# A change to a kernel

A Trainium2 kernel in raw Bass. Each change is traced through the code before it is run; then its result is given, and at the end why.

## The inputs

The reference program's inputs, by name, type and shape:

~~~text
x: float32 [32, 64, 1024]
cond_128: float32 [32, 128]
fside_S_0: float32 [64]
L0_cond_weight: float32 [64, 16, 9]
L0_cond_c_weight: float32 [64, 128]
L0_ffn_weight: float32 [1024, 1024]
L0_ffn_bias: float32 [1024]
L0_ffn_s_in2: float32 [1]
~~~

## The kernel

This version passes the check below. Lines that stand in the diff are not repeated here, as marked.

~~~python
from contextlib import ExitStack
import concourse.bass as bass
from concourse import mybir
ALU = mybir.AluOpType
ACT = mybir.ActivationFunctionType
AXX = mybir.AxisListType.X
F32 = mybir.dt.float32
BF16 = mybir.dt.bfloat16
U32 = mybir.dt.uint32
U16 = mybir.dt.uint16
P = 128
BANK = 512
F8_MAX = 448.0
F4_MAX = 6.0
QB = 16
# ... lines 16 to 22 stand in the diff
    CO, CG, KT = cw.shape
    D = cond.shape[1]
    N = w.shape[0]
    G = S // CG
    PAD = KT // 2
    R = 8
    NK = P // B
    LK = L // NK
    HALO = LK + 2 * PAD
    NWIN = LK // R + 1
    PAIRS = 2 * G
    LP = LK // 2
    COLS = LP * CG
    NB = LP // QB
    SC = NB * CG
    HALF = COLS // 2
    BLK = R * CG
    PERBANK = BANK // BLK
    NT = N // P
    KTILES = L // P
    WS = NT * L // QB
# ... lines 44 to 49 stand in the diff
        def sb(name, shape, dt):
            return ctx.enter_context(nc.sbuf_tensor(name, shape, dt))
        def pb(name, shape, dt):
            return ctx.enter_context(nc.psum_tensor(name, shape, dt))
        def sem(name):
            return ctx.enter_context(nc.semaphore(name))
        ident = sb("ident", [P, P], F32)
        ident16 = sb("ident16", [P, P], BF16)
        ones = sb("ones", [P, B], F32)
        cond_in = sb("cond_in", [B, D], F32)
# ... lines 60 to 66 stand in the diff
        offs16 = sb("offs16", [3 * B, CO], BF16)
        offs_hi = sb("offs_hi", [B, 2, CO], BF16)
        spread = sb("spread", [3 * B, NK, B], BF16)
        toep = sb("toep", [P, G, 2, R, CG], F32)
        s2x = sb("s2x", [P, 1], F32)
        s2w = sb("s2w", [P, 1], F32)
        per6 = sb("per6", [P, 2], F32)
        rec_s2 = sb("rec_s2", [P, 2], F32)
        rec_up = sb("rec_up", [P, 2], F32)
        undo = sb("undo", [P, 1], F32)
        peak1 = sb("peak1", [P, 1], F32)
# ... lines 78 to 88 stand in the diff
        sk = sb("sk", [P, WS], F32)
        st, sm = sv, se
        sf_x = [sb(f"sf_x{i}", [P, SC], BF16) for i in range(2)]
# ... lines 92 to 102 stand in the diff
        wq_t = sb("wq_t", [P, KTILES, N], BF16)
        rows = [w_in[:, i, :] for i in range(RES)]
        zsum = pb("zsum", [P, 4, BANK], F32)
        turn = [pb(f"turn{i}", [P, BANK], F32) for i in range(2)]
        ffn = [pb(f"ffn{i}", [P, BANK], F32) for i in range(2)]
        made = sem("made")
# ... lines 109 to 115 stand in the diff
        taps_cut = sem("taps_cut")
        turned = sem("turned")
        cleared = sem("cleared")
        windows_cut = sem("windows_cut")
        offs_step = sem("offs_step")
# ... lines 121 to 158 stand in the diff
            sp.dma_start(cond_in[:], cond).then_inc(small_in, 16)
            sp.dma_start(ccw_in[:], ccw).then_inc(small_in, 16)
            sp.dma_start(fside_in[:], fside.rearrange("(a n) -> a n", a=1)).then_inc(small_in, 16)
            sp.dma_start(s2x[:], s_in2.rearrange("(a n) -> a n", a=1).broadcast_to([P, 1])).then_inc(small_in, 16)
# ... lines 163 to 198 stand in the diff
        def _(pool):
            nc.gpsimd.memset(ident[:], 1.0).then_inc(made, 1)
# ... lines 201 to 212 stand in the diff
            pool.wait_ge(w_peak1, 1)
            nc.gpsimd.partition_all_reduce(peak_all[:], peak1[:], P, bass.bass_isa.ReduceOp.max).then_inc(w_peak_all, 1)
            pool.wait_ge(bias_in, 16)
            for n in range(G * AT):
                pool.wait_ge(rows_in[n % RES], 16 * NK * (n // RES + 1))
                nc.gpsimd.tensor_tensor(rows[n % RES], rows[n % RES], bias_b[:], ALU.add).then_inc(biased, 1)
        @block.tensor
        def _(pe):
            step = [0]
            def turn_bank():
                n = step[0]
                step[0] += 1
                if n >= 2:
                    pe.wait_ge(cleared, n - 1)
                return turn[n % 2]
            def windows(g):
                for s in range(XT_STEPS):
                    t = turn_bank()
                    for i, v in enumerate(range(s * PERBANK, min(NWIN, (s + 1) * PERBANK))):
                        if v % 11 == 0:
                            pe.wait_ge(windows_cut, 3 * g + v // 11 + 1)
                        last = nc.tensor.transpose(t[:, i * P:(i + 1) * P],
                                                   xwin[:, v].rearrange("p c r -> p (c r)"), ident[:])
# ... lines 236 to 250 stand in the diff
                        nc.tensor.matmul(z[:, (t - 1) * BLK:(t + 1) * BLK], xcol[:, b0 + t, :], tp,
                                         start=False, stop=False)
# ... lines 253 to 285 stand in the diff
            nc.tensor.transpose(t[:, B:B + CO], ccw_in[:], ident[0:CO, 0:CO]).then_inc(turned, 1)
            pe.wait_ge(taps_cut, 2 * R)
            for part in range(2):
                t = turn_bank()
                for r in range(R):
                    u = (part + 1) * R - r - 1
                    last = nc.tensor.transpose(t[:, r * CO:(r + 1) * CO], cw_win[:, u].rearrange("p c r -> p (c r)"),
                                               ident[0:CO, 0:CO])
                last.then_inc(turned, 1)
# ... lines 295 to 327 stand in the diff
            def next_bank():
                n = step[0]
                step[0] += 1
# ... lines 331 to 341 stand in the diff
                    act.wait_ge(conv_done, 4 * g)
                for s in range(XT_STEPS):
                    n = min(NWIN, (s + 1) * PERBANK) - s * PERBANK
# ... lines 345 to 361 stand in the diff
            t = next_bank()
            nc.scalar.copy(cond_t[:], t[:, 0:B])
            nc.scalar.copy(ccw_t[:], t[:, B:B + CO]).then_inc(cleared, 1)
            for part in range(2):
                t = next_bank()
                dst = toep[:, :, 1 - part].rearrange("p g r o -> p r g o")
                nc.scalar.copy(dst, t[:].rearrange("p (r g o) -> p r g o", r=R, g=G)).then_inc(cleared, 1)
            t = next_bank()
            nc.scalar.copy(offs[:, 0], t[0:B, 0:CO]).then_inc(cleared, 1)
# ... lines 371 to 395 stand in the diff
                    dve.wait_ge(scale_step, s0)
                steps["scale"] += 1
                if k == 0:
                    ins = nc.vector.tensor_scalar(sv[:, :n], peaks, per6[:, which:which + 1], F8_MAX, ALU.mult, ALU.min)
                elif k == 1:
                    ins = nc.vector.tensor_scalar(se[:, :n].bitcast(U32), sv[:, :n].bitcast(U32), 0x7F800000, None,
                                                  ALU.bitwise_and)
                elif k == 2:
                    ins = nc.vector.tensor_scalar(sk[:, :n], se[:, :n], F8_NORMAL, ROUND_F8, ALU.max, ALU.mult)
                elif k == 3:
                    ins = nc.vector.tensor_tensor(st[:, :n], sv[:, :n], sk[:, :n], ALU.add)
                elif k == 4:
                    ins = nc.vector.tensor_tensor(sf, st[:, :n], sk[:, :n], ALU.subtract)
                elif k == 5:
                    ins = nc.vector.tensor_scalar(sm[:, :n], sf, F8_TINY, rec_up[:, which:which + 1], ALU.max, ALU.mult)
# ... lines 411 to 486 stand in the diff
            nc.vector.tensor_tensor(offs[:, 1], offs[:, 0], offs_hi[:, 0], ALU.subtract).then_inc(offs_step, 1)
            dve.wait_ge(offs_step, 2)
            nc.vector.tensor_copy(offs_hi[:, 1], offs[:, 1]).then_inc(offs_step, 1)
            dve.wait_ge(offs_step, 3)
            nc.vector.tensor_tensor(offs[:, 2], offs[:, 1], offs_hi[:, 1], ALU.subtract).then_inc(offs_step, 1)
            nc.vector.tensor_scalar(per6[:, 0:1], s2x[:], 1.0 / F4_MAX, None, ALU.mult).then_inc(consts, 1)
# ... lines 493 to 563 stand in the diff
    import numpy as _np
    import concourse.bacc as _bacc
    from concourse import mybir as _mybir
    from concourse.bass_utils import run_bass_kernel_spmd as _run
    nc = _bacc.Bacc("TRN2", target_bir_lowering=False, num_devices=1)
    arrays, args = {}, []
    for name in _INS:
        a = _np.ascontiguousarray(inputs[name])
        arrays[f"in_{name}_dram"] = a
        args.append(nc.dram_tensor(f"in_{name}_dram", a.shape, _mybir.dt.from_np(a.dtype), kind="ExternalInput").ap())
    for i, (shape, dtype) in enumerate(_OUTS):
        dt = _mybir.dt.from_np(_np.dtype(dtype))
        args.append(nc.dram_tensor(f"out_{i}_dram", shape, dt, kind="ExternalOutput").ap())
    adaln_ffn(nc, *args)
    r = _run(nc, [arrays], core_ids=[0])
    got = tuple(r.results[0][f"out_{i}_dram"] for i in range(len(_OUTS)))
    return got[0]
~~~

## The check

Each version is built for the chip and then run in the instruction-level simulator with its race detector on. The run must end, and the outputs must be finite and agree with the reference within bounds. A version can fail by a data race, a semaphore race, a deadlock, NaN or inf, wrong values, a read of memory that it has not written, or a refusal by the build. The simulator fills memory that was never written with NaN and refuses most reads of bytes that still belong to an earlier tile. The race detector takes semaphore waits and drains, with what follows from them, as order. Queue order serves between TensorE's matmuls and transposes, except in the row-tile case below; on another engine it does not order a compute instruction's write after an earlier compute instruction's read, whatever the distance. It also counts as data races, when nothing orders them, two engines on one PSUM bank and 32-partition quadrant, reads included; two matmuls from different row tiles of one tiling mode into one bank and quadrant; and two Pool instructions in which different Q7 cores both read or both write the same 16 partitions, the cores being counted from each operand's start partition. A wait on an engine's compute instruction covers its earlier compute instructions. Most reads of SBUF or PSUM bytes last written under another tensor's name are refused, padding included.

## Change 1, to the kernel above

~~~diff
--- before.py
+++ after.py
@@ -16,7 +16,8 @@
 F8_TINY = 2.0 ** -9
 F8_NORMAL = 2.0 ** -6
 ROUND_F8 = 1.5 * 2.0 ** 20
-ROUND_F4 = 63.0
+SQUARE = 11.76
+OFFSET = 71.5
 TIES_DOWN = 1.0 + 2.0 ** -21
 def adaln_ffn(nc: bass.Bass, x, cond, fside, cw, ccw, w, wbias, s_in2, out):
     B, S, L = x.shape
@@ -44,6 +45,7 @@
     AT = CG // NK
     XT_STEPS = (NWIN + PERBANK - 1) // PERBANK
     RES = NT
+    RING = 4
     WU = NT // 2
     assert B * NK == P and CG * R == P and LP == P and CO == S and BLK == P and N == L
     with ExitStack() as ctx:
@@ -60,7 +62,6 @@
         ccw_in = sb("ccw_in", [CO, D], F32)
         fside_in = sb("fside_in", [1, CO], F32)
         cw_pad = sb("cw_pad", [CO, CG, KT + 2 * R], F32)
-        cw_win = sb("cw_win", [CO, 2 * R, CG, R], F32)
         cond_t = sb("cond_t", [D, B], F32)
         ccw_t = sb("ccw_t", [D, CO], F32)
         offs = sb("offs", [B, 3, CO], F32)
@@ -78,11 +79,11 @@
         peak_all = sb("peak_all", [P, 1], F32)
         rec_peak = sb("rec_peak", [P, 1], F32)
         bias_b = sb("bias_b", [P, N], F32)
-        xin = [sb(f"xin{i}", [P, CG, HALO], F32) for i in range(2)]
+        xin = sb("xin", [P, CG, HALO], F32)
         xwin = sb("xwin", [P, NWIN, CG, R], F32)
         xcol = sb("xcol", [P, NWIN, P], F32)
         w_in = sb("w_in", [P, NT, L], F32)
-        peaks_x = [sb(f"peaks_x{i}", [P, SC], F32) for i in range(2)]
+        peaks_x = sb("peaks_x", [P, SC], F32)
         peaks_w = sb("peaks_w", [P, WS], F32)
         sv = sb("sv", [P, WS], F32)
         se = sb("se", [P, WS], F32)
@@ -92,11 +93,12 @@
         inv_x = sb("inv_x", [P, SC], F32)
         sf_w = sb("sf_w", [P, WS], BF16)
         inv_w = sb("inv_w", [P, WS], F32)
-        scaled = [sb(f"scaled{i}", [P, COLS], F32) for i in range(2)]
+        zs = [sb(f"zs{i}", [P, COLS], F32) for i in range(RING)]
+        cw_win = zs[RING - 1][0:CO, :].rearrange("p (u c r) -> p u c r", u=2 * R, c=CG)
+        ws = sb("ws", [P, COLS], F32)
         q_top = sb("q_top", [P, COLS], BF16)
         q_lim = sb("q_lim", [P, COLS], BF16)
         q_add = sb("q_add", [P, COLS], BF16)
-        q_sum = q_top
         q_val = sb("q_val", [P, COLS], BF16)
         coded = [sb(f"coded{i}", [P, COLS], BF16) for i in range(2)]
         xq_t = [sb(f"xq_t{i}", [P, 2, NK, CG, B], BF16) for i in range(2)]
@@ -109,7 +111,7 @@
         small_in = sem("small_in")
         bias_in = sem("bias_in")
         taps_in = sem("taps_in")
-        xin_in = [sem(f"xin_in{i}") for i in range(2)]
+        xin_in = sem("xin_in")
         w_landed = [sem(f"w_landed{i}") for i in range(NT)]
         rows_in = [sem(f"rows_in{i}") for i in range(RES)]
         rows_out = [sem(f"rows_out{i}") for i in range(RES)]
@@ -121,38 +123,55 @@
         offs_set = sem("offs_set")
         conv_done = sem("conv_done")
         ffn_done = sem("ffn_done")
+        kept = sem("kept")
         x_peak = sem("x_peak")
         w_peak = sem("w_peak")
         w_peak1 = sem("w_peak1")
         w_peak_all = sem("w_peak_all")
         consts = sem("consts")
         scale_step = sem("scale_step")
-        was_scaled = sem("was_scaled")
-        round_step = sem("round_step")
+        x_divided = sem("x_divided")
+        w_divided = sem("w_divided")
+        topped = sem("topped")
+        limited = sem("limited")
+        squared = sem("squared")
+        offset = sem("offset")
+        summed = sem("summed")
+        rounded = sem("rounded")
         x_coded = sem("x_coded")
         w_coded = sem("w_coded")
         biased = sem("biased")
         finished = sem("finished")
         x_tok = x.rearrange("b (g a q) l -> g a q b l", g=G, q=NK)
         out_tok = out.rearrange("b (g a q) l -> g a q b l", g=G, q=NK)
-        hi = [scaled[i][:, :].bitcast(U16).rearrange("p (n two) -> p n two", two=2)[:, :, 1] for i in range(2)]
-        def xstep(g):
-            return XORDER[("x", g)]
-        def qstep(i):
-            return XORDER[("q", i)]
-        order = [("x", 0)] + [("q", 0)] + [("w", j) for j in range(NT)] + [("x", 1)]
-        for i in range(2, PAIRS + 1):
-            if i % 2 and i // 2 + 1 < G:
-                order.append(("x", i // 2 + 1))
-            order.append(("q", i - 1))
-        XORDER, at = {}, 4
-        for kind, n in order:
-            XORDER[(kind, n)] = at
-            at += {"x": XT_STEPS, "q": 2, "w": 1}[kind]
-        def unit_of_x(i):
-            return i if i == 0 else i + WU
-        def conv_free(i, c):
-            return 2 * unit_of_x(i - 1) + c + 1
+        UNITS = ([("x", 0)] + [("w", m) for m in range(WU // 2)] + [("x", 1)] + [("w", m) for m in range(WU // 2, WU)]
+                 + [("x", i) for i in range(2, PAIRS)])
+        SCHEDULE = [("cut", 0), ("windows", 0), ("sums", 0), ("cut", 1), ("sums", 1), ("windows", 1), ("sums", 2),
+                    ("square", 0), ("cut", 2), ("sums", 3), ("windows", 2), ("codes", 0), ("square", 1), ("sums", 4),
+                    ("codes", 1), ("square", 2), ("codes", 2), ("cut", 3), ("square", 3), ("codes", 3)]
+        SCHEDULE += [("rows", u) for u in range(AT)]
+        SCHEDULE += [("square", 4), ("sums", 5), ("codes", 4), ("windows", 3), ("square", 5), ("codes", 5)]
+        SCHEDULE += [("rows", u) for u in range(AT, 2 * AT)]
+        SCHEDULE += [("sums", 6), ("square", 6), ("codes", 6), ("square", 7), ("codes", 7)]
+        SCHEDULE += [("rows", u) for u in range(2 * AT, 2 * AT + 2)] + [("sums", 7)]
+        SCHEDULE += [("rows", u) for u in range(2 * AT + 2, 3 * AT)]
+        SCHEDULE += [("square", 8), ("codes", 8)]
+        SCHEDULE += [("rows", u) for u in range(3 * AT, 4 * AT)]
+        SCHEDULE += [("square", 9), ("codes", 9)]
+        SCHEDULE += [("rows", u) for u in range(4 * AT, 5 * AT)]
+        SCHEDULE += [("square", 10), ("codes", 10)]
+        SCHEDULE += [("rows", u) for u in range(5 * AT, 6 * AT)]
+        SCHEDULE += [("square", 11), ("codes", 11)]
+        SCHEDULE += [("rows", u) for u in range(6 * AT, 8 * AT)]
+        FIRST, at = {}, 4
+        for kind, n in SCHEDULE:
+            FIRST[kind, n] = at
+            at += {"windows": XT_STEPS, "codes": 2}.get(kind, 0)
+        FINISH = {n: max(0, 4 * (n - 5)) for n in range(len(UNITS) + 1)}
+        def unit_of(kind, n):
+            return UNITS.index((kind, n))
+        def rows_of(u):
+            return u // (2 * AT), u // AT % 2, u % AT
         block = ctx.enter_context(nc.Block())
         @block.sync
         def _(sp):
@@ -163,36 +182,43 @@
             sp.wait_ge(made, 3)
             sp.dma_start(cw_pad[:, :, R:R + KT], cw).then_inc(taps_in, 16)
             def load_group(g):
-                if g >= 2:
-                    sp.wait_ge(windows_cut, 3 * (g - 1))
+                if g:
+                    sp.wait_ge(windows_cut, 3 * g)
                 for k in range(NK):
-                    lo, hi_ = max(0, k * LK - PAD), min(L, (k + 1) * LK + PAD)
+                    lo, end = max(0, k * LK - PAD), min(L, (k + 1) * LK + PAD)
                     at = lo - (k * LK - PAD)
-                    sp.dma_start(xin[g % 2][k * B:(k + 1) * B, :, at:at + hi_ - lo],
-                                 x[:, g * CG:(g + 1) * CG, lo:hi_]).then_inc(xin_in[g % 2], 16)
+                    sp.dma_start(xin[k * B:(k + 1) * B, :, at:at + end - lo],
+                                 x[:, g * CG:(g + 1) * CG, lo:end]).then_inc(xin_in, 16)
             def load_rows(n):
-                if n >= RES:
-                    sp.wait_ge(rows_out[n % RES], 16 * NK * (n // RES))
+                if n < RES:
+                    sp.wait_ge(w_divided, n + 1)
+                else:
+                    sp.wait_ge(rows_out[n % RES], 16 * NK)
                 for q in range(NK):
                     sp.dma_start(rows[n % RES][q * B:(q + 1) * B, :],
                                  x_tok[n // AT, n % AT, q]).then_inc(rows_in[n % RES], 16)
+            def store_rows(n):
+                g, a = n // AT, n % AT
+                sp.wait_ge(finished, g * 2 * AT + AT + a + 1)
+                for q in range(NK):
+                    sp.dma_start(out_tok[g, a, q], rows[n % RES][q * B:(q + 1) * B, :]).then_inc(rows_out[n % RES], 16)
             load_group(0)
             for j in range(NT):
                 sp.dma_start(w_in[:, j, :], w[j * P:(j + 1) * P, :]).then_inc(w_landed[j], 16)
+                if j == NT // 2 - 1:
+                    load_group(1)
             sp.dma_start(bias_b[:], wbias.rearrange("(a n) -> a n", a=1).broadcast_to([P, N])).then_inc(bias_in, 16)
-            load_group(1)
-            sp.wait_ge(was_scaled, 2 * (WU + 1))
-            for n in range(RES):
+            load_group(2)
+            for n in range(AT):
+                load_rows(n)
+            load_group(3)
+            for n in range(AT, 2 * AT):
                 load_rows(n)
             for n in range(G * AT):
-                if n % AT == 0 and 2 <= n // AT + 2 < G:
-                    load_group(n // AT + 2)
-                sp.wait_ge(finished, 2 * (n + 1))
-                for q in range(NK):
-                    sp.dma_start(out_tok[n // AT, n % AT, q],
-                                 rows[n % RES][q * B:(q + 1) * B, :]).then_inc(rows_out[n % RES], 16)
-                if n + RES < G * AT:
-                    load_rows(n + RES)
+                store_rows(n)
+                if n % AT == AT - 1 and n + AT + 1 < G * AT:
+                    for m in range(AT):
+                        load_rows(n + AT + 1 + m)
             for i in range(RES):
                 sp.wait_ge(rows_out[i], 16 * NK * (G * AT // RES))
         @block.gpsimd
@@ -201,12 +227,11 @@
             nc.gpsimd.memset(ident16[:], 1.0).then_inc(made, 1)
             nc.gpsimd.memset(cw_pad[:], 0.0).then_inc(made, 1)
             nc.gpsimd.memset(ones[:], 1.0).then_inc(made, 1)
-            for i in range(2):
-                pool.wait_ge(made, 4 + 2 * i)
-                nc.gpsimd.memset(xin[i][0:B, :, 0:PAD], 0.0).then_inc(made, 1)
-                pool.wait_ge(made, 5 + 2 * i)
-                nc.gpsimd.memset(xin[i][P - B:P, :, HALO - PAD:HALO], 0.0).then_inc(made, 1)
-            pool.wait_ge(made, 8)
+            pool.wait_ge(made, 4)
+            nc.gpsimd.memset(xin[0:B, :, 0:PAD], 0.0).then_inc(made, 1)
+            pool.wait_ge(made, 5)
+            nc.gpsimd.memset(xin[P - B:P, :, HALO - PAD:HALO], 0.0).then_inc(made, 1)
+            pool.wait_ge(made, 6)
             for m in (ident, ident16):
                 nc.gpsimd.affine_select(out=m[:], in_=m[:], compare_op=ALU.is_equal, fill=0.0, base=0,
                                         pattern=[[-1, P]], channel_multiplier=1).then_inc(made, 1)
@@ -236,15 +261,15 @@
                     last.then_inc(turned, 1)
             def convolve(i, c):
                 g, h = i // 2, i % 2
-                if 2 * i + c >= 2:
-                    pe.wait_ge(was_scaled, conv_free(i, c))
+                if i:
+                    pe.wait_ge(kept, 2 * (i - 1) + c + 1)
                 for bb in range(2):
                     z = zsum[:, 2 * c + bb, :]
                     b0 = PERBANK * (4 * h + 2 * c + bb)
                     nc.tensor.matmul(z, spread[:].rearrange("p k b -> p (k b)"),
                                      offs16[:, None, g * CG:(g + 1) * CG].broadcast_to([3 * B, BANK // CG, CG]),
                                      start=True, stop=False)
-                    pe.wait_ge(cleared, xstep(g) + min(b0 // PERBANK + 2, XT_STEPS))
+                    pe.wait_ge(cleared, FIRST["windows", g] + min(b0 // PERBANK + 2, XT_STEPS))
                     tp = toep[:, g].rearrange("p s r o -> p (s r o)")
                     nc.tensor.matmul(z[:, 0:BLK], xcol[:, b0, :], tp[:, BLK:], start=False, stop=False)
                     for t in range(1, PERBANK):
@@ -253,33 +278,30 @@
                     last = nc.tensor.matmul(z[:, BANK - BLK:], xcol[:, b0 + PERBANK, :], tp[:, :BLK],
                                             start=False, stop=True)
                 last.then_inc(conv_done, 1)
-            def turn_codes(i):
-                pe.wait_ge(x_coded, i + 1)
-                v = coded[unit_of_x(i) % 2][:].rearrange("p (l o) -> p l o", o=CG)
-                for o8 in range(2):
+            def turn_codes(n):
+                kind, i = UNITS[n]
+                pe.wait_ge(x_coded if kind == "x" else w_coded, i + 1)
+                for s in range(2):
                     t = turn_bank()[:].bitcast(BF16)
-                    for o in range(CG // 2):
-                        last = nc.tensor.transpose(t[:, o * P:(o + 1) * P], v[:, :, o8 * (CG // 2) + o], ident16[:])
+                    for m in range(P // CG):
+                        if kind == "x":
+                            src = coded[n % 2][:].rearrange("p (l o) -> p l o", o=CG)[:, :, s * (P // CG) + m]
+                        else:
+                            src = coded[n % 2][:, s * L + m * P:s * L + (m + 1) * P]
+                        last = nc.tensor.transpose(t[:, m * P:(m + 1) * P], src, ident16[:])
                     last.then_inc(turned, 1)
-            def turn_weight(j):
-                pe.wait_ge(w_coded, j // 2 + 1)
-                t = turn_bank()[:].bitcast(BF16)
-                cd = coded[(1 + j // 2) % 2]
-                for kt in range(KTILES):
-                    c0 = (j % 2) * L + kt * P
-                    last = nc.tensor.transpose(t[:, kt * P:(kt + 1) * P], cd[:, c0:c0 + P], ident16[:])
-                last.then_inc(turned, 1)
             def project(u):
-                g, a, nh = u // (2 * AT), u // 2 % AT, u % 2
+                g, nh, a = rows_of(u)
                 if u >= 2:
                     pe.wait_ge(finished, u - 1)
-                pe.wait_ge(cleared, qstep(2 * g + 1) + 2)
+                n = max(unit_of("x", 2 * g + 1), unit_of("w", (nh + 1) * WU // 2 - 1))
+                pe.wait_ge(cleared, FIRST["codes", n] + 2)
                 for kt in range(KTILES):
                     lhs = xq_t[g % 2][:, kt % 2, kt // 2, a * NK:(a + 1) * NK, :].rearrange("p o b -> p (o b)")
-                    last = nc.tensor.matmul(ffn[nh][:], lhs, wq_t[:, kt, nh * BANK:(nh + 1) * BANK],
+                    last = nc.tensor.matmul(ffn[u % 2][:], lhs, wq_t[:, kt, nh * BANK:(nh + 1) * BANK],
                                             start=kt == 0, stop=kt == KTILES - 1)
                 last.then_inc(ffn_done, 1)
-            pe.wait_ge(made, 10)
+            pe.wait_ge(made, 8)
             pe.wait_ge(small_in, 64)
             t = turn_bank()
             nc.tensor.transpose(t[:, 0:B], cond_in[:], ident[0:B, 0:B])
@@ -295,33 +317,18 @@
             t = turn_bank()
             nc.tensor.matmul(t[0:B, 0:CO], cond_t[:], ccw_t[:], start=True, stop=False)
             nc.tensor.matmul(t[0:B, 0:CO], ones[0:1, 0:B], fside_in[:], start=False, stop=True).then_inc(turned, 1)
-            windows(0)
-            pe.wait_ge(offs_set, 6)
-            for i in range(2):
-                for c in range(2):
-                    convolve(i, c)
-                if i == 1:
-                    turn_codes(0)
-            for j in range(NT):
-                turn_weight(j)
-            windows(1)
-            unit = 0
-            for i in range(2, PAIRS + 3):
-                if i < PAIRS:
-                    convolve(i, 0)
-                n = 4 if i >= 3 else 0
-                for _ in range(n // 2):
-                    project(unit)
-                    unit += 1
-                if i < PAIRS:
-                    convolve(i, 1)
-                if i % 2 and i // 2 + 1 < G:
-                    windows(i // 2 + 1)
-                for _ in range(n // 2):
-                    project(unit)
-                    unit += 1
-                if i <= PAIRS:
-                    turn_codes(i - 1)
+            for kind, n in SCHEDULE:
+                if kind == "windows":
+                    windows(n)
+                elif kind == "sums":
+                    if n == 0:
+                        pe.wait_ge(offs_set, 6)
+                    for c in range(2):
+                        convolve(n, c)
+                elif kind == "codes":
+                    turn_codes(n)
+                elif kind == "rows":
+                    project(n)
         @block.scalar
         def _(act):
             step = [0]
@@ -331,11 +338,11 @@
                 act.wait_ge(turned, n + 1)
                 return turn[n % 2]
             def cut_windows(g):
-                act.wait_ge(xin_in[g % 2], 16 * NK * (g // 2 + 1))
+                act.wait_ge(xin_in, 16 * NK * (g + 1))
                 if g >= 1:
-                    act.wait_ge(turned, xstep(g - 1) + XT_STEPS)
+                    act.wait_ge(turned, FIRST["windows", g - 1] + XT_STEPS)
                 for s in range(3):
-                    src = xin[g % 2][:, :, R * 11 * s:R * 11 * (s + 1)].rearrange("p c (t r) -> p t c r", r=R)
+                    src = xin[:, :, R * 11 * s:R * 11 * (s + 1)].rearrange("p c (t r) -> p t c r", r=R)
                     nc.scalar.copy(xwin[:, 11 * s:11 * (s + 1)], src).then_inc(windows_cut, 1)
             def copy_windows(g):
                 if g >= 1:
@@ -345,17 +352,36 @@
                     t = next_bank()
                     nc.scalar.copy(xcol[:, s * PERBANK:s * PERBANK + n, :],
                                    t[:, 0:n * P].rearrange("p (t m) -> p t m", m=P)).then_inc(cleared, 1)
-            def copy_codes(i):
+            def keep_sums(i):
+                if i >= RING:
+                    act.wait_ge(topped, unit_of("x", i - RING) + 1)
+                for c in range(2):
+                    act.wait_ge(conv_done, 2 * i + c + 1)
+                    z = zsum[:, 2 * c:2 * c + 2, :].rearrange("p z n -> p (z n)")
+                    d = zs[i % RING][:].rearrange("p (l t o) -> p t l o", t=NB, o=CG)
+                    nc.scalar.copy(d[:, c * NB // 2:(c + 1) * NB // 2],
+                                   z.rearrange("p (t l o) -> p t l o", l=QB, o=CG)).then_inc(kept, 1)
+            def copy_codes(n):
+                kind, i = UNITS[n]
                 g, h = i // 2, i % 2
-                if g >= 2 and h == 0:
+                if kind == "x" and g >= 2 and h == 0:
                     act.wait_ge(ffn_done, 2 * AT * (g - 1))
-                for o8 in range(2):
-                    t = next_bank()[:].bitcast(BF16).rearrange("p (o k b) -> p o k b", k=NK, b=B)
-                    dst = xq_t[g % 2][:, h, :, o8 * (CG // 2):(o8 + 1) * (CG // 2), :]
-                    nc.scalar.copy(dst.rearrange("p k o b -> p o k b"), t).then_inc(cleared, 1)
-            def copy_weight(j):
-                t = next_bank()[:].bitcast(BF16).rearrange("p (k n) -> p k n", n=P)
-                nc.scalar.copy(wq_t[:, :, j * P:(j + 1) * P], t).then_inc(cleared, 1)
+                for s in range(2):
+                    t = next_bank()[:].bitcast(BF16)
+                    if kind == "x":
+                        dst = xq_t[g % 2][:, h, :, s * (P // CG):(s + 1) * (P // CG), :].rearrange("p k o b -> p o k b")
+                        src = t.rearrange("p (o k b) -> p o k b", k=NK, b=B)
+                    else:
+                        dst = wq_t[:, :, (2 * i + s) * P:(2 * i + s + 1) * P]
+                        src = t.rearrange("p (k n) -> p k n", n=P)
+                    nc.scalar.copy(dst, src).then_inc(cleared, 1)
+            def square(n):
+                act.wait_ge(limited, n + 1)
+                if n:
+                    act.wait_ge(rounded, n)
+                nc.scalar.activation(q_add[:], q_lim[:], ACT.Square, scale=SQUARE ** 0.5).then_inc(squared, 1)
+                act.wait_ge(squared, n + 1)
+                nc.scalar.activation(q_add[:], q_add[:], ACT.Copy, bias=OFFSET).then_inc(offset, 1)
             act.wait_ge(taps_in, 16)
             for u in range(2 * R):
                 nc.scalar.copy(cw_win[:, u], cw_pad[:, :, u + 1:u + 1 + R]).then_inc(taps_cut, 1)
@@ -371,25 +397,24 @@
             for s in range(3):
                 blk = slice(s * B, (s + 1) * B)
                 nc.scalar.copy(spread[blk], ident16[blk, None, blk].broadcast_to([B, NK, B])).then_inc(offs_set, 1)
-            cut_windows(0)
             act.wait_ge(offs_step, 4)
             nc.scalar.copy(offs16[0:B], offs_hi[:, 0]).then_inc(offs_set, 1)
             nc.scalar.copy(offs16[B:2 * B], offs_hi[:, 1]).then_inc(offs_set, 1)
             nc.scalar.copy(offs16[2 * B:], offs[:, 2]).then_inc(offs_set, 1)
-            copy_windows(0)
-            cut_windows(1)
-            copy_codes(0)
-            for j in range(NT):
-                copy_weight(j)
-            copy_windows(1)
-            for i in range(2, PAIRS + 1):
-                if i % 2 and i // 2 + 1 < G:
-                    cut_windows(i // 2 + 1)
-                    copy_windows(i // 2 + 1)
-                copy_codes(i - 1)
+            for kind, n in SCHEDULE:
+                if kind == "cut":
+                    cut_windows(n)
+                elif kind == "windows":
+                    copy_windows(n)
+                elif kind == "sums":
+                    keep_sums(n)
+                elif kind == "codes":
+                    copy_codes(n)
+                elif kind == "square":
+                    square(n)
         @block.vector
         def _(dve):
-            steps = {"scale": 0, "round": 0, "half": 0}
+            steps = {"scale": 0, "unit": 0}
             def scale_step_of(k, peaks, n, which, sf, inv):
                 s0 = steps["scale"]
                 if k:
@@ -411,76 +436,61 @@
                 else:
                     ins = nc.vector.reciprocal(inv, sm[:, :n])
                 ins.then_inc(scale_step, 1)
-            def round_step_of(k, n, sf_view, done):
-                r0 = steps["round"]
-                if k == 0:
-                    dve.wait_ge(was_scaled, 2 * (n + 1))
+            def top(n):
+                kind, i = UNITS[n]
+                dve.wait_ge(*((x_divided, i + 1) if kind == "x" else (w_divided, 2 * i + 2)))
+                src = (zs[i % RING] if kind == "x" else ws)[:].bitcast(U16).rearrange("p (n two) -> p n two", two=2)
+                nc.vector.tensor_scalar(q_top[:].bitcast(U16), src[:, :, 1], 1, None, ALU.bitwise_or).then_inc(topped, 1)
+            def limit(n):
+                dve.wait_ge(topped, n + 1)
+                nc.vector.tensor_scalar(q_lim[:], q_top[:], F4_MAX, -F4_MAX, ALU.min, ALU.max).then_inc(limited, 1)
+            def add_offset(n):
+                dve.wait_ge(offset, n + 1)
+                nc.vector.tensor_tensor(q_val[:], q_lim[:], q_add[:], ALU.add).then_inc(summed, 1)
+            def take_offset(n):
+                dve.wait_ge(summed, n + 1)
+                nc.vector.tensor_tensor(q_val[:], q_val[:], q_add[:], ALU.subtract).then_inc(rounded, 1)
+            def times_scale(n):
+                kind, i = UNITS[n]
+                dve.wait_ge(rounded, n + 1)
+                if n >= 2:
+                    dve.wait_ge(turned, FIRST["codes", n - 2] + 2)
+                if kind == "x":
+                    v = [t[:].rearrange("p (l s) -> p l s", s=SC) for t in (coded[n % 2], q_val)]
+                    sf = sf_x[i % 2][:, None, :].broadcast_to([P, QB, SC])
                 else:
-                    dve.wait_ge(round_step, r0)
-                steps["round"] += 2 if k == 2 else k < 5
-                if k == 0:
-                    nc.vector.tensor_scalar(q_top[:].bitcast(U16), hi[n % 2], 1, None,
-                                            ALU.bitwise_or).then_inc(round_step, 1)
-                elif k == 1:
-                    nc.vector.tensor_scalar(q_lim[:], q_top[:], F4_MAX, -F4_MAX, ALU.min, ALU.max).then_inc(round_step, 1)
-                elif k == 2:
-                    nc.vector.tensor_scalar(q_add[:].bitcast(U16), q_lim[:].bitcast(U16), 0x7FFF, None,
-                                            ALU.bitwise_and).then_inc(round_step, 1)
-                    dve.wait_ge(round_step, r0 + 1)
-                    nc.vector.tensor_scalar(q_add[:], q_add[:], 1.5, ROUND_F4, ALU.max,
-                                            ALU.mult).then_inc(round_step, 1)
-                elif k == 3:
-                    nc.vector.tensor_tensor(q_sum[:], q_lim[:], q_add[:], ALU.add).then_inc(round_step, 1)
-                elif k == 4:
-                    nc.vector.tensor_tensor(q_val[:], q_sum[:], q_add[:], ALU.subtract).then_inc(round_step, 1)
-                else:
-                    dst, src, sf = sf_view
-                    nc.vector.tensor_tensor(dst, src, sf, ALU.mult).then_inc(done, 1)
-            def x_view(i):
-                n = unit_of_x(i)
-                v = lambda t: t[:].rearrange("p (l s) -> p l s", s=SC)
-                return v(coded[n % 2]), v(q_val), sf_x[i % 2][:, None, :].broadcast_to([P, QB, SC])
-            def w_view(m):
+                    nb = P // QB
+                    v = [t[:].rearrange("p (k l s) -> p k l s", l=QB, s=nb) for t in (coded[n % 2], q_val)]
+                    sf = sf_w[:, i * SC:(i + 1) * SC].rearrange("p (k s) -> p k s", s=nb)
+                    sf = sf[:, :, None, :].broadcast_to([P, 2 * KTILES, QB, nb])
+                nc.vector.tensor_tensor(v[0], v[1], sf, ALU.mult).then_inc(x_coded if kind == "x" else w_coded, 1)
+            def peak_x(i):
+                dve.wait_ge(kept, 2 * i + 2)
+                nc.vector.tensor_reduce(peaks_x[:], zs[i % RING][:].rearrange("p (l s) -> p s l", s=SC), AXX, ALU.max,
+                                        apply_absolute_value=True).then_inc(x_peak, 1)
+            def divide_x(i):
+                z = zs[i % RING][:].rearrange("p (l s) -> p l s", s=SC)
+                nc.vector.tensor_tensor(z, z, inv_x[:, None, :].broadcast_to([P, QB, SC]), ALU.mult).then_inc(x_divided, 1)
+            def peak_w(j):
+                dve.wait_ge(w_landed[j], 16)
+                nc.vector.tensor_reduce(peaks_w[:, j * (L // QB):(j + 1) * (L // QB)],
+                                        w_in[:, j, :].rearrange("p (s l) -> p s l", l=QB), AXX, ALU.max,
+                                        apply_absolute_value=True).then_inc(w_peak, 1)
+            def divide_w(j):
                 nb = P // QB
-                v = lambda t: t[:].rearrange("p (k l s) -> p k l s", l=QB, s=nb)
-                sf = sf_w[:, m * SC:(m + 1) * SC].rearrange("p (k s) -> p k s", s=nb)
-                return v(coded[(1 + m) % 2]), v(q_val), sf[:, :, None, :].broadcast_to([P, 2 * KTILES, QB, nb])
-            def coded_free(n):
-                if n < 2:
-                    return
-                m = n - 2
-                if m == 0 or m > WU:
-                    dve.wait_ge(turned, qstep(0 if m == 0 else m - WU) + 2)
-                else:
-                    dve.wait_ge(turned, XORDER[("w", 2 * m - 1)] + 1)
-            def peak_x(i, c):
-                dve.wait_ge(conv_done, 2 * i + c + 1)
-                z = zsum[:, 2 * c:2 * c + 2, :].rearrange("p z n -> p (z n)")
-                nc.vector.tensor_reduce(peaks_x[i % 2][:, c * SC // 2:(c + 1) * SC // 2].rearrange("p (t o) -> p t o", o=CG),
-                                        z.rearrange("p (t l o) -> p t o l", l=QB, o=CG), AXX, ALU.max,
-                                        apply_absolute_value=True).then_inc(x_peak, 1)
-            def divide_x(i, c):
-                n = unit_of_x(i)
-                z = zsum[:, 2 * c:2 * c + 2, :].rearrange("p z n -> p (z n)").rearrange("p (t l o) -> p t l o", l=QB, o=CG)
-                d = scaled[n % 2][:].rearrange("p (l t o) -> p t l o", t=NB, o=CG)[:, c * NB // 2:(c + 1) * NB // 2]
-                v = inv_x[:, c * SC // 2:(c + 1) * SC // 2].rearrange("p (t o) -> p t o", o=CG)
-                nc.vector.tensor_tensor(d, z, v[:, :, None, :].broadcast_to([P, NB // 2, QB, CG]),
-                                        ALU.mult).then_inc(was_scaled, 1)
-            def divide_w(m, j):
-                n, nb = 1 + m, P // QB
-                src = w_in[:, 2 * m + j, :].rearrange("p (s l) -> p s l", l=QB)
-                d = scaled[n % 2][:, j * L:(j + 1) * L].rearrange("p (k l s) -> p k s l", l=QB, s=nb)
-                v = inv_w[:, (2 * m + j) * (L // QB):(2 * m + j + 1) * (L // QB)]
-                nc.vector.tensor_tensor(d, src.rearrange("p (k s) l -> p k s l", s=nb),
-                                        v.rearrange("p (k s) -> p k s", s=nb)[:, :, :, None].broadcast_to([P, KTILES, nb, QB]),
-                                        ALU.mult).then_inc(was_scaled, 1)
+                src = w_in[:, j, :].rearrange("p (k s l) -> p k s l", l=QB, s=nb)
+                d = ws[:, j % 2 * L:(j % 2 + 1) * L].rearrange("p (k l s) -> p k s l", l=QB, s=nb)
+                v = inv_w[:, j * (L // QB):(j + 1) * (L // QB)].rearrange("p (k s) -> p k s", s=nb)
+                nc.vector.tensor_tensor(d, src, v[:, :, :, None].broadcast_to([P, KTILES, nb, QB]),
+                                        ALU.mult).then_inc(w_divided, 1)
             def finish(u):
-                n, nh = u // 2, u % 2
+                g, nh, a = rows_of(u)
+                n = g * AT + a
                 dve.wait_ge(ffn_done, u + 1)
                 if nh == 0:
                     dve.wait_ge(biased, n + 1)
                 r = rows[n % RES][:, nh * BANK:(nh + 1) * BANK]
-                nc.vector.scalar_tensor_tensor(r, ffn[nh][:], undo[:], r, ALU.mult, ALU.add).then_inc(finished, 1)
+                nc.vector.scalar_tensor_tensor(r, ffn[u % 2][:], undo[:], r, ALU.mult, ALU.add).then_inc(finished, 1)
             dve.wait_ge(cleared, 4)
             nc.vector.tensor_copy(offs_hi[:, 0], offs[:, 0]).then_inc(offs_step, 1)
             dve.wait_ge(offs_step, 1)
@@ -493,71 +503,89 @@
             nc.vector.reciprocal(rec_s2[:, 0:1], s2x[:]).then_inc(consts, 1)
             dve.wait_ge(consts, 2)
             nc.vector.tensor_scalar(rec_up[:, 0:1], rec_s2[:, 0:1], TIES_DOWN, None, ALU.mult).then_inc(consts, 1)
-            for j in range(NT):
-                dve.wait_ge(w_landed[j], 16)
-                nc.vector.tensor_reduce(peaks_w[:, j * (L // QB):(j + 1) * (L // QB)],
-                                        w_in[:, j, :].rearrange("p (s l) -> p s l", l=QB), AXX, ALU.max,
-                                        apply_absolute_value=True).then_inc(w_peak, 1)
+            def scale_x(k, i):
+                scale_step_of(k, peaks_x[:], SC, 0, sf_x[i % 2][:], inv_x[:])
+            for j in range(NT // 2):
+                peak_w(j)
+            dve.wait_ge(consts, 3)
+            peak_x(0)
+            dve.wait_ge(x_peak, 1)
+            for k in range(7):
+                scale_x(k, 0)
+            dve.wait_ge(scale_step, 7)
+            divide_x(0)
+            peak_w(NT // 2)
+            top(0)
+            peak_w(NT // 2 + 1)
+            limit(0)
+            for j in range(NT // 2 + 2, NT):
+                peak_w(j)
             dve.wait_ge(w_peak, NT)
             nc.vector.tensor_reduce(peak1[:], peaks_w[:], AXX, ALU.max).then_inc(w_peak1, 1)
-            dve.wait_ge(consts, 3)
-            for c in range(2):
-                peak_x(0, c)
-            dve.wait_ge(x_peak, 2)
-            for k in range(7):
-                scale_step_of(k, peaks_x[0][:], SC, 0, sf_x[0][:], inv_x[:])
-            dve.wait_ge(scale_step, 7)
-            for c in range(2):
-                divide_x(0, c)
+            add_offset(0)
             dve.wait_ge(w_peak_all, 1)
             nc.vector.reciprocal(rec_peak[:], peak_all[:]).then_inc(consts, 1)
             dve.wait_ge(consts, 4)
             nc.vector.tensor_scalar(s2w[:], rec_peak[:], F8_MAX * F4_MAX, None, ALU.mult).then_inc(consts, 1)
+            take_offset(0)
             dve.wait_ge(consts, 5)
             nc.vector.tensor_scalar(per6[:, 1:2], s2w[:], 1.0 / F4_MAX, None, ALU.mult).then_inc(consts, 1)
             nc.vector.reciprocal(rec_s2[:, 1:2], s2w[:]).then_inc(consts, 1)
+            times_scale(0)
             dve.wait_ge(consts, 7)
             nc.vector.tensor_scalar(rec_up[:, 1:2], rec_s2[:, 1:2], TIES_DOWN, None, ALU.mult).then_inc(consts, 1)
             nc.vector.tensor_scalar(undo[:], rec_s2[:, 1:2], rec_s2[:, 0:1], None, ALU.mult).then_inc(consts, 1)
             dve.wait_ge(consts, 9)
             for k in range(7):
                 scale_step_of(k, peaks_w[:], WS, 1, sf_w[:], inv_w[:])
-                if k < 6:
-                    round_step_of(k, 0, x_view(0), x_coded)
             dve.wait_ge(scale_step, 14)
-            for j in range(2):
-                divide_w(0, j)
-            for m in range(WU):
-                coded_free(1 + m)
-                for k in range(6):
-                    round_step_of(k, 1 + m, w_view(m), w_coded)
-                    if m + 1 < WU and k in (0, 2):
-                        divide_w(m + 1, k // 2)
-            unit = 0
-            for i in range(1, PAIRS + 3):
-                if i < PAIRS:
-                    peak_x(i, 0)
-                fin = 2 if i >= 3 else 0
-                for _ in range(fin):
-                    finish(unit)
-                    unit += 1
-                if i < PAIRS:
-                    peak_x(i, 1)
-                    dve.wait_ge(x_peak, 2 * i + 2)
-                if 1 < i <= PAIRS:
-                    coded_free(unit_of_x(i - 1))
-                for k in range(7):
-                    if i < PAIRS:
-                        scale_step_of(k, peaks_x[i % 2][:], SC, 0, sf_x[i % 2][:], inv_x[:])
-                    if 1 < i <= PAIRS and k < 6:
-                        round_step_of(k, unit_of_x(i - 1), x_view(i - 1), x_coded)
-                if i < PAIRS:
-                    dve.wait_ge(scale_step, 7 * (i + 2))
-                    for c in range(2):
-                        divide_x(i, c)
-                for _ in range(fin):
-                    finish(unit)
-                    unit += 1
+            def finish_next():
+                u = steps["unit"]
+                if n >= len(UNITS) - 8 and u < 2 * AT * G and u < FINISH[n]:
+                    finish(u)
+                    steps["unit"] += 1
+            for n in range(1, len(UNITS) + 1):
+                kind, i = UNITS[n] if n < len(UNITS) else ("", 0)
+                if kind == "w":
+                    divide_w(2 * i)
+                    divide_w(2 * i + 1)
+                    if n > 1:
+                        add_offset(n - 1)
+                    top(n)
+                    if n > 1:
+                        take_offset(n - 1)
+                    limit(n)
+                    if n > 1:
+                        times_scale(n - 1)
+                elif kind == "x":
+                    finish_next()
+                    finish_next()
+                    peak_x(i)
+                    dve.wait_ge(x_peak, i + 1)
+                    scale_x(0, i)
+                    finish_next()
+                    scale_x(1, i)
+                    add_offset(n - 1)
+                    scale_x(2, i)
+                    take_offset(n - 1)
+                    scale_x(3, i)
+                    times_scale(n - 1)
+                    scale_x(4, i)
+                    finish_next()
+                    scale_x(5, i)
+                    scale_x(6, i)
+                    dve.wait_ge(scale_step, steps["scale"])
+                    divide_x(i)
+                    top(n)
+                    limit(n)
+                else:
+                    for _ in range(4):
+                        finish_next()
+                    add_offset(n - 1)
+                    take_offset(n - 1)
+                    times_scale(n - 1)
+            for u in range(steps["unit"], 2 * AT * G):
+                finish(u)
 _INS = ["x", "cond_128", "fside_S_0", "L0_cond_weight", "L0_cond_c_weight", "L0_ffn_weight", "L0_ffn_bias", "L0_ffn_s_in2"]
 _OUTS = [((32, 64, 1024), "float32")]
 def kernel(**inputs):
~~~

### Trace

**Step 1. The diff in order.**
- Constants: `ROUND_F4` goes; `SQUARE`, `OFFSET`, `RING = 4` come.
- SBUF: one `xin`, one `peaks_x`; `scaled` becomes four `zs` plus `ws`; `cw_win` becomes a view of `zs[3]`; `q_sum` goes.
- Semaphores: one `xin_in`; new `kept`, `x_divided`, `w_divided`, `topped`, `limited`, `squared`, `offset`, `summed`, `rounded`.
- `UNITS`, `SCHEDULE`, `FIRST`, `FINISH` replace `XORDER`.
- SP: `load_group`, `load_rows`, `store_rows` in a new order. Pool: `made` now ends at 8.
- PE and ACT walk `SCHEDULE`; ACT copies `zsum` into `zs` and does the square and offset.
- DVE: rounding is split into `top`, `limit`, `add_offset`, `take_offset`, `times_scale`; `finish` is paced by `FINISH`.

**Step 2. Sizes.** With x of 32 x 64 x 1024 and the assert: B=32, NK=4, CG=16, G=4, AT=4, LK=256, COLS=2048, SC=128, NT=8, WU=4, PAIRS=8, XT_STEPS=9. NWIN is 33. Three cuts of 11 windows cover 264 columns, so HALO is 264 and PAD is 4. SBUF per partition: +40960 (`zs`, `ws`), -16384 (`scaled`), -8192 (`cw_win`), -16896 (`xin`), -512 (`peaks_x`), a net shrink of 1024 bytes. Space is no concern.

**Step 3. Does the `cw_win` alias collide?** ACT writes it as `zs[3]` and PE transposes it in the prologue. `keep_sums(3)` first waits for `conv_done` 7, from a PE instruction after those transposes. That wait covers them, and the name is one, `zs3`.

**Step 4. Single `xin`.** `load_group(g)` waits `windows_cut, 3 * g`, which is all cuts of group g-1. Group g+1 is issued only after ACT has waited `xin_in` 64(g+1), so counts cannot mix. The memset edges are outside the loaded columns (block 0 starts at column 4, block 3 ends at 260). ACT's first cut follows a `turned` wait, and PE had waited `made, 8`: four memsets, two edges, two selects. The count agrees.

**Step 5. Turn banks.** The prologue takes 4. `FIRST`: windows 0 at 4, windows 1 at 13, windows 2 at 22, codes 0 at 31, 1 at 33, 2 at 35, 3 at 37, 4 at 39, windows 3 at 41, codes 5 at 50, 6 at 52, 7 at 54. PE and ACT walk the same list, so their step counts match. `copy_windows(1)` needs `conv_done` 4, after sums 1; windows 2 needs 8, after sums 3; windows 3 needs 12, after sums 5. All precede.

**Step 6. `zsum` banks.** `convolve(i, c)` waits `kept` 2(i-1)+c+1, the copy of the same two banks. `keep_sums` waits `conv_done` 2i+c+1. DVE no longer reads these banks, so no bank conflict appears.

**Step 7. Is `q_val` overwritten too early?** In the "w" branch `times_scale(n-1)` comes after `limit(n)`, so `offset` n+1 does not cover it through `limited`. However ACT performs codes n-1 before square n everywhere in `SCHEDULE` (codes 1 before square 2, codes 4 before square 5, codes 6 before square 7). PE waited `x_coded` or `w_coded` for them, so `add_offset(n)` is ordered after the read. `q_add` is guarded by `act.wait_ge(rounded, n)`; `q_lim` by the `summed` wait; `ws` by `limit`'s wait on `topped`.

**Step 8. Pacing of the tail: does each `finish` wait on something reachable?** `UNITS` is x0, w0, w1, x1, w2, w3, x2, x3, x4, x5, x6, x7, at indices 0 to 11. `FINISH[n]` is 4(n-5): 4 at n=6, 8 at n=7, 12 at n=8.

n=6 (x2): `finish(0)` and `finish(1)` need `ffn_done` 1 and 2. Rows 0 and 1 need only codes 3, and `times_scale(3)` ran at n=4. Row 2 needs `finished` 1, row 3 needs 2; both arrive. PE goes on to sums 5, codes 4, windows 3; ACT reaches square 5; `add_offset(5)` passes; `times_scale(5)` lets codes 5 run. Units 0 to 3 are finished.

n=7 (x3): `finish(4)` and `finish(5)` need rows 4 and 5, which follow codes 5 and need `finished` 3 and 4, both present. Rows 6 and 7 then run, sums 6 runs, square 6 yields `offset` 7, and `times_scale(6)` raises `x_coded` to 3. Units 4 to 7 are finished, then `top(7)` and `limit(7)`.

n=8 (x4): the branch opens with `finish_next()`. `steps["unit"]` is 8, n >= 4, and 8 < 12, so `finish(8)` is emitted with `dve.wait_ge(ffn_done, 9)`.

**Step 9. Who supplies `ffn_done` 9?** Only `project` increments it in the printed code, once per row unit, so the ninth is `project(8)`. `rows_of(8)` is (1, 0, 0), so it waits for `cleared` FIRST["codes", 7] + 2 = 56. PE also places rows 8 after `("codes", 7)`. `turn_codes(7)` has kind x and i=3, and waits `x_coded` 4. The first four increments of `x_coded` come from `times_scale` of units 0, 3, 6, 7, so the fourth is `times_scale(7)`.

`times_scale(7)` is emitted as `times_scale(n - 1)` in DVE iteration n=8, after `scale_x(3, i)`, hence behind `finish(8)` in DVE's queue. The Trainium skill page on PSUM states that the VectorE queue is strict FIFO, so it cannot pass the blocked wait.

The cycle is: DVE `finish(8)` on PE row 8, on PE codes 7, on DVE `times_scale(7)`, behind `finish(8)`. `finish_next` reads the loop's n when called, so no stale index avoids it. It depends on no timing.

**Step 10. Remaining places.** `copy_codes` for x4 wants `ffn_done` 8, already met. `load_rows(n)` for n below 8 waits for the matching `w_divided`. `keep_sums(6)` wants `topped` 7, met at n=6. None of these breaks the cycle or fails before it. The arithmetic with `SQUARE` and `OFFSET` reaches no output comparison, since the run stops first.

**Step 11. Weighing.** Ordering of the buffers closes wherever traced. The wait of `finish(8)` before `times_scale(7)` is certain on every schedule, so the run should stop with DVE, PE and then ACT and SP waiting. The forecast is a deadlock.

Verdict before the run: it deadlocks (chance of passing: 4 in 100).

### Result

The version deadlocked.

~~~text
DeadlockException: Deadlock detected!
simulate(): machine quiescent with 11 timeline(s) still parked — deadlock:
  Core 0: PE waits for DVE, DVE waits for PE.
  Core 0: PE is stuck at I-930 (EventSemaphore, just before kernel.py:291): x_coded (Sem152) is 3 and must be >= 4. DVE I-1830 (TensorTensor, kernel.py:466) would add 1, but comes 14 instructions after I-1806, where DVE is stuck; 4 more instructions would add to it.
  Core 0: DVE is stuck at I-1806 (EventSemaphore, just before kernel.py:493): ffn_done (Sem136) is 8 and must be >= 9. PE I-957 (Matmult, kernel.py:301) would add 1, but comes 25 instructions after I-930, where PE is stuck; 23 more instructions would add to it.
  Core 0: ACT is stuck at I-1522 (TensorCopy, kernel.py:377): turned (Sem130) is 54 and must be >= 55. PE I-938 (Matmult, kernel.py:291) would add 1, but comes 8 instructions after I-930, where PE is stuck; 9 more instructions would add to it.
  Core 0: SP is stuck at I-167 (DMACopy, kernel.py:204): finished (Sem155) is 8 and must be >= 13. DVE I-1807 
~~~

## Trying a fix

Steps 8 and 9 found this. DVE at I-1806 is `finish(8)`, wanting `ffn_done` 9; PE at I-930 wants `x_coded` 4 from `times_scale(7)`, I-1830. `FINISH[8]` must stay at 8, while `FINISH[6]` and `FINISH[7]` keep feeding rows 2 to 7. SP's line is cut.

~~~diff
--- before.py
+++ after.py
@@ -168,5 +168,5 @@
             FIRST[kind, n] = at
             at += {"windows": XT_STEPS, "codes": 2}.get(kind, 0)
-        FINISH = {n: max(0, 4 * (n - 5)) for n in range(len(UNITS) + 1)}
+        FINISH = {n: 4 * max(0, n - 5 - (n >= 8)) for n in range(len(UNITS) + 1)}
         def unit_of(kind, n):
             return UNITS.index((kind, n))
~~~

Targets become 4, 8, 8, 12, 16, 20, 24 for n=6 to 12. Rows 8 to 11 are finished at n=9, after `times_scale(7)`; each later group likewise follows its codes, and sums 7 precedes row 10. The last eight units fall to the closing loop. No buffer or semaphore count changes. The remaining risk is a race or wrong rounding from `SQUARE` and `OFFSET` that the stop hid; both look sound on recounting. Chance of passing: 86 in 100.

The patched version passed the check.

The pass confirms that delaying units 8 onward breaks the cycle and that no second fault that the check catches stood behind it; rounding stayed within the check's bounds. It does not show how the patched version runs on a chip, where it was not run. The patch cures the fault without a new wait. The loop now issues 24 finishes instead of 28, leaving eight to the closing loop.

## Why change 1 failed

The deciding rule is that each engine takes its waits in its own program order; the message shows it ("comes 14 instructions after I-1806"), and the PSUM page of the Trainium skill calls the VectorE queue strict FIFO. Before the change, units 8 to 11 were finished in iteration i=5, after x3 was rounded at i=4.

A chip would hang too (not run): the skill's page on debugging hangs names unsatisfiable semaphore waits as a cause.

The trace in hindsight. The forecast was right. Step 9 decided it, with step 8 supplying `steps["unit"]` = 8 against a table value of 12. The message prints the two waits that step 9 names. ACT's `turned` at 54 agrees with step 5's start of codes 7, and SP's need of 13 is `store_rows(4)`. Step 2 takes HALO, and so PAD, from the three cuts rather than from a printed KT. The first result did not settle the arithmetic that step 10 left open; the patched version's pass shows it within the check's bounds.

To carry over. When one engine's loop is repaced against another engine's schedule, take each wait at the iteration that emits it and check that every increment of the waiting engine on which that wait depends, directly or through other engines, is emitted earlier in the waiting engine's own stream.
